# A change to a kernel

A Trainium2 kernel in Tile for eight cores. Each change is traced through the code before it is run; then its result is given, and at the end why.

## The inputs

From the reference program:

~~~python
kernel_name = 'mk_adj_resnorm_d2_adj_r2_f175dc'
_drawn_inputs = setup_float32
def setup_float32(seed: int=0):
    np.random.seed(seed)
    _w = jnp.asarray
    def _rec_inputs():
        import jax
        import jax.numpy as jnp
        _gk = jax.random.key(0)
        x = 7.22e-05 + 1 * jax.random.normal(jax.random.fold_in(_gk, 1), (4096, 256), jnp.float32)
        _w = (1.0 + jnp.arange(4096, dtype=jnp.float32)) ** (-0.5)
        _w = _w / _w.mean()
        _pij = jnp.clip(0.00195312 * _w[:, None] * _w[None, :], 0.0, 1.0)
        _a = jax.random.uniform(jax.random.fold_in(_gk, 2), (4096, 4096)) < _pij
        _a = jnp.logical_or(_a, jnp.eye(4096, dtype=bool))
        _af = _a.astype(jnp.float32)
        _af = _af * jax.random.uniform(jax.random.fold_in(_gk, 3), (4096, 4096), jnp.float32, 0.05, 1)
        adj = _af
        return (x, adj)
    x, adj = _rec_inputs()
    def _L0_gnn_setup():
        import jax, jax.numpy as jnp
        import numpy as np
        N, NFEAT, NHID = (8192, 256, 256)
        def _gc_layer(x, adj, W):
            support = adj @ x
            h = jnp.concatenate([x, support], axis=1)
            return h @ W
        key = jax.random.key(0)
        k1, k2, k3, k4 = jax.random.split(key, 4)
        x = jax.random.normal(k1, (N, NFEAT), dtype=jnp.float32)
        adj = jax.random.uniform(k2, (N, N), dtype=jnp.float32)
        stdv1 = 1.0 / np.sqrt(NHID)
        W1 = jax.random.uniform(k3, (2 * NFEAT, NHID), dtype=jnp.float32, minval=-stdv1, maxval=stdv1)
        W2 = jax.random.uniform(k4, (2 * NHID, NHID), dtype=jnp.float32, minval=-stdv1, maxval=stdv1)
        return {'x': x, 'adj': adj, 'W1': W1, 'W2': W2}
    _L0_gnn_all = _L0_gnn_setup()
    _L0_gnn_in = {k: v for k, v in _L0_gnn_all.items() if k in ('W1', 'W2')}
    del _L0_gnn_all
    def _L1_gnn_setup():
        import jax, jax.numpy as jnp
        import numpy as np
        N = 4096
        D_IN = 256
        D_OUT = 256
        EDGE_P = 0.004
        def _xavier_uniform(key, fan_in, fan_out):
            bound = np.sqrt(6.0 / (fan_in + fan_out))
            return jax.random.uniform(key, (fan_in, fan_out), jnp.float32, -bound, bound)
        key = jax.random.key(0)
        kx, ks, kw, ku = jax.random.split(key, 4)
        x = jax.random.normal(kx, (N, D_IN), dtype=jnp.float32)
        S = (jax.random.uniform(ks, (N, N), dtype=jnp.float32) < EDGE_P).astype(jnp.float32)
        W = _xavier_uniform(kw, D_IN, D_OUT)
        U = _xavier_uniform(ku, D_OUT, D_OUT)
        return {'x': x, 'S': S, 'W': W, 'U': U}
    _L1_gnn_all = _L1_gnn_setup()
    _L1_gnn_in = {k: v for k, v in _L1_gnn_all.items() if k in ('W', 'U')}
    del _L1_gnn_all
    return {'x': x, 'adj': adj, 'L0_gnn_W1': _L0_gnn_in['W1'], 'L0_gnn_W2': _L0_gnn_in['W2'], 'L1_gnn_W': _L1_gnn_in['W'], 'L1_gnn_U': _L1_gnn_in['U']}
def setup_float32(seed=0):
    import zlib
    import numpy as np
    out = dict(_drawn_inputs(seed))
    spreads = {}
    factors = {}
    for name, (base, spread) in spreads.items():
        noise = np.random.default_rng([zlib.crc32(name.encode()), seed]).standard_normal(out[name].shape)
        drawn = base * np.exp(spread * noise) if base else spread * noise
        out[name] = jnp.asarray(drawn.astype(out[name].dtype))
    for name, factor in factors.items():
        out[name] = (out[name] * factor).astype(out[name].dtype)
    return out
def setup_inputs():
    return {k: jnp.asarray(v).astype(jnp.bfloat16) for k, v in setup_float32(0).items()}
~~~

## The kernel

This version passes the check below. Lines that stand in the diff are not repeated here, as marked.

~~~python
import contextlib
import concourse.bass as bass
import concourse.tile as tile
from concourse import mybir
from concourse.masks import make_identity
BF = mybir.dt.bfloat16
# ... lines 7 to 12 stand in the diff
def input_shard_spec():
    return {"adj": (("core_a", "core_b", "hbm"), None)}
def kernel(tc, ins, outs):
    nc = tc.nc
    x, adj, out = ins["x"], ins["adj"], outs[0]
    pid_sp = nc.sync.partition_id()
    pid_dve = nc.vector.partition_id()
    with contextlib.ExitStack() as st:
        const = st.enter_context(tc.tile_pool(name="const", bufs=1))
# ... lines 22 to 28 stand in the diff
        make_identity(nc, ident[:])
        mhalf = const.tile([128, 2], F32, name="mhalf")
# ... lines 31 to 64 stand in the diff
        Am = const.tile([128, 2, 256], BF, name="Am")
# ... lines 66 to 83 stand in the diff
                nc.tensor.matmul(p[:], selfT[:, f, t * 128:(t + 1) * 128], W[:, f, :], start=(f == 0), stop=False)
# ... lines 85 to 192 stand in the diff
                    for f in range(2):
                        nc.tensor.matmul(p[:, g, :], Am[:, f, g * 128:(g + 1) * 128], x1T[:, t, f, :],
                                         start=(f == 0), stop=(f == 1))
                nc.scalar.copy(out=qT[:, t], in_=p[:])
                p = po.tile([128, 256], F32, name="hrp", tag="o")
# ... lines 198 to 224 stand in the diff
                    nc.vector.tensor_copy(out=x1T[:, t], in_=tp[:])
                    inc = cc.remote_dma_broadcast_einops(X1T[t], x1T[:, t], remote_sem=cc.sems[t],
                                                         repeat="R p f i -> S p R f i")
                    cc.wait_inc(cc.sems[t], inc, acquire=[X1T[t]])
                def hr_send(h):
# ... lines 230 to 245 stand in the diff
                q_hr(0)
                rows2(3)
                x1_send(2)
                q_hr(1)
                x1_send(3)
                q_hr(2)
# ... lines 252 to 346 stand in the diff
~~~

## The check

Each version is built for the chip and then run in the instruction-level simulator with its race detector on. The run must end, and the outputs must be finite and agree with the reference within bounds. A version can fail by a data race, a semaphore race, a deadlock, NaN or inf, wrong values, a read of memory that it has not written, or a refusal by the build. The simulator fills memory that was never written with NaN and refuses most reads of bytes that still belong to an earlier tile. Tile gives a tile its slot at its first write; tiles of one tag take their slots in the order in which the code first writes them, while other ready work may be reordered; a deadlock over slots is found when the kernel is built.

## Change 1, to the kernel above

~~~diff
--- before.py
+++ after.py
@@ -7,6 +7,7 @@
 F32 = mybir.dt.float32
 ALU = mybir.AluOpType
 ACTF = mybir.ActivationFunctionType
+ENG = mybir.EngineType
 NEG = -1.0e30
 EPS = 1e-5
 GROUPS = [list(range(8))]
@@ -22,7 +23,7 @@
         big = st.enter_context(tc.tile_pool(name="big", bufs=1))
         work = st.enter_context(tc.tile_pool(name="work", bufs=2))
         small = st.enter_context(tc.tile_pool(name="small", bufs=4))
-        pa = st.enter_context(tc.tile_pool(name="pa", bufs=4, space=bass.MemoryType.PSUM))
+        pa = st.enter_context(tc.tile_pool(name="pa", bufs=2, space=bass.MemoryType.PSUM))
         pt = st.enter_context(tc.tile_pool(name="pt", bufs=2, space=bass.MemoryType.PSUM))
         po = st.enter_context(tc.tile_pool(name="po", bufs=2, space=bass.MemoryType.PSUM))
         ident = const.tile([128, 128], BF, name="ident")
@@ -31,34 +32,18 @@
         nc.vector.memset(mhalf[:], -0.5)
         A = [big.tile([128, 2, 4096], BF, name="A%d" % h, tag="abuf", bufs=2) for h in range(2)]
         X = [big.tile([128, 16, 256], BF, name="X%d" % h, tag="xx%d" % h) for h in range(2)]
+        AT = big.tile([128, 32, 512], BF, name="AT")
+        MB = big.tile([128, 4, 4096], BF, name="MB")
+        H1p = [big.tile([128, 2, 8, 256], BF, name="H1%d" % h, tag="h1%d" % h) for h in range(2)]
+        H1 = [H1p[s // 2][:, s % 2] for s in range(4)]
+        X1p = [big.tile([128, 2, 8, 2, 128], BF, name="X1T%d" % h, tag="xx%d" % h) for h in range(2)]
+        X1T = [X1p[c // 2][:, c % 2] for c in range(4)]
+        HR = [big.tile([128, 8, 2, 256], BF, name="HR%d" % h, tag="hr%d" % h) for h in range(2)]
         xl = const.tile([128, 4, 256], BF, name="xl")
         W1 = const.tile([128, 4, 256], BF, name="W1")
         W2 = const.tile([128, 4, 256], BF, name="W2")
         Wt = const.tile([128, 2, 256], BF, name="Wt")
         Ut = const.tile([128, 2, 256], BF, name="Ut")
-        def load_a(eng, h, c0, c1):
-            eng.dma_start(out=A[h][:, :, c0:c1],
-                          in_=adj[h * 256:(h + 1) * 256, c0:c1].rearrange("(t p) j -> p t j", p=128))
-        def load_x(eng, c0, c1):
-            eng.dma_start(out=X[c0 // 2048][:, c0 % 2048 // 128:((c1 - 1) % 2048 + 1) // 128, :], in_=x[c0:c1, :].rearrange("(k p) f -> p k f", p=128))
-        with tc.manual_schedule(engines={mybir.EngineType.SP}):
-            cuts = [0, 512, 1024, 2048, 3072, 4096]
-            for c0, c1 in zip(cuts[:-1], cuts[1:]):
-                load_a(nc.sync, 0, c0, c1)
-                load_x(nc.sync, c0, c1)
-            nc.sync.dma_start(out=xl[:], in_=x[bass.ds(pid_sp * 512, 512), :].rearrange("(t p) f -> p t f", p=128))
-            nc.sync.dma_start(out=W1[:], in_=ins["L0_gnn_W1"].rearrange("(k p) f -> p k f", p=128))
-            for c in range(4):
-                load_a(nc.sync, 1, c * 1024, (c + 1) * 1024)
-            nc.sync.dma_start(out=W2[:], in_=ins["L0_gnn_W2"].rearrange("(k p) f -> p k f", p=128))
-            nc.sync.dma_start(out=Wt[:], in_=ins["L1_gnn_W"].rearrange("(k p) f -> p k f", p=128))
-            nc.sync.dma_start(out=Ut[:], in_=ins["L1_gnn_U"].rearrange("(k p) f -> p k f", p=128))
-        AT = big.tile([128, 32, 512], BF, name="AT")
-        MB = big.tile([128, 4, 4096], BF, name="MB")
-        H1 = [big.tile([128, 8, 2, 256], BF, name="H1%d" % h, tag="h1%d" % h) for h in range(2)]
-        X1p = [big.tile([128, 2, 8, 2, 128], BF, name="X1T%d" % h, tag="xx%d" % h) for h in range(2)]
-        X1T = [X1p[c // 2][:, c % 2] for c in range(4)]
-        HR = [big.tile([128, 8, 2, 256], BF, name="HR%d" % h, tag="hr%d" % h) for h in range(2)]
         UT = const.tile([128, 2, 256], BF, name="UT")
         WT = const.tile([128, 2, 256], BF, name="WT")
         V = const.tile([128, 2, 256], BF, name="V")
@@ -66,18 +51,32 @@
         y1 = const.tile([128, 4, 256], F32, name="y1")
         x1b = const.tile([128, 4, 256], BF, name="x1b")
         ob = const.tile([128, 4, 256], BF, name="ob")
-        hl = const.tile([128, 4, 256], BF, name="hl")
-        hr = const.tile([128, 4, 256], BF, name="hr")
+        hl = const.tile([128, 4, 256], BF, name="hl", tag="hl")
         xlT = const.tile([128, 2, 512], BF, name="xlT")
         hlT = const.tile([128, 2, 512], BF, name="hlT")
         x1T = const.tile([128, 4, 2, 128], BF, name="x1T")
         qT = const.tile([128, 4, 2, 128], BF, name="qT")
-        def transpose_rows(src, dst, t0, nt):
-            tp = pt.tile([128, 2, nt, 128], BF, name="tpr", tag="tp")
-            for f in range(2):
-                for t in range(nt):
-                    nc.tensor.transpose(tp[:, f, t, :], src[:, t0 + t, f * 128:(f + 1) * 128], ident[:])
-            nc.vector.tensor_copy(out=dst[:, :, t0 * 128:(t0 + nt) * 128].rearrange("p f (t i) -> p f t i", t=nt), in_=tp[:])
+        def after(inst, *others):
+            for o in others:
+                tc.add_manual_dep(inst.ins, o.ins.name, mybir.DependencyInfo(
+                    mybir.DependencyClass.Sync, mybir.DependencyReason.DATA), reason="dma order")
+        def load_at(h, c0, c1):
+            nc.sync.dma_start_transpose(out=AT[:, c0 // 128:c1 // 128, h * 256:(h + 1) * 256],
+                                        in_=adj[h * 256:(h + 1) * 256, c0:c1])
+        def load_x(c0, c1):
+            nc.sync.dma_start(out=X[c0 // 2048][:, c0 % 2048 // 128:((c1 - 1) % 2048 + 1) // 128, :],
+                              in_=x[c0:c1, :].rearrange("(k p) f -> p k f", p=128))
+        def load_w(dst, name):
+            return nc.sync.dma_start(out=dst[:], in_=ins[name].rearrange("(k p) f -> p k f", p=128))
+        with tc.manual_schedule(engines={ENG.SP}):
+            cuts = [0, 512, 1024, 2048, 3072, 4096]
+            for c0, c1 in zip(cuts[:-1], cuts[1:]):
+                load_at(0, c0, c1)
+                load_x(c0, c1)
+            nc.sync.dma_start(out=xl[:], in_=x[bass.ds(pid_sp * 512, 512), :].rearrange("(t p) f -> p t f", p=128))
+            load_w(W1, "L0_gnn_W1")
+            for c in range(4):
+                load_at(1, c * 1024, (c + 1) * 1024)
         def gc_rows(t, selfT, supT, W):
             p = po.tile([128, 256], F32, name="hrow", tag="o")
             for f in range(2):
@@ -85,108 +84,112 @@
             for f in range(2):
                 nc.tensor.matmul(p[:], supT[f], W[:, 2 + f, :], start=False, stop=(f == 1))
             return p
-        ev = [0]
-        def adj_T(h, k0, nk):
-            tp = pt.tile([128, nk, 2, 128], BF, name="tpa", tag="tp")
-            for kk in range(nk):
-                for t in range(2):
-                    nc.tensor.transpose(tp[:, kk, t, :], A[h][:, t, (k0 + kk) * 128:(k0 + kk + 1) * 128], ident[:])
-            dst = AT[:, k0:k0 + nk, h * 256:(h + 1) * 256].rearrange("p k (t i) -> p k t i", t=2)
-            ev[0] += 1
-            if ev[0] % 2:
-                nc.vector.tensor_copy(out=dst, in_=tp[:])
-            else:
-                nc.scalar.copy(out=dst, in_=tp[:])
-        def layernorm_stats(src, nt):
-            mv = small.tile([128, 2, 2], F32, name="mv")
-            for t in range(nt):
-                stats = small.tile([128, 6], F32, name="stats")
-                nc.vector.bn_stats(out=stats[:], in_=src[:, t, :])
-                nc.vector.bn_aggr(out=mv[:, t, :], in_=stats[:])
-            ve = small.tile([128, 2], F32, name="ve")
-            rstd = small.tile([128, 2], F32, name="rstd")
-            nc.gpsimd.tensor_scalar(out=ve[:, 0:nt], in0=mv[:, 0:nt, 1], scalar1=EPS, scalar2=None, op0=ALU.add)
-            nc.gpsimd.tensor_tensor(out=rstd[:, 0:nt], in0=ve[:, 0:nt], in1=mhalf[:, 0:nt], op=ALU.pow)
+        def transpose_rows(src, dst, t0, nt):
+            tp = pt.tile([128, 2, nt, 128], BF, name="tpr", tag="tp")
+            for f in range(2):
+                for t in range(nt):
+                    nc.tensor.transpose(tp[:, f, t, :], src[:, t0 + t, f * 128:(f + 1) * 128], ident[:])
+            nc.vector.tensor_copy(out=dst[:, :, t0 * 128:(t0 + nt) * 128].rearrange("p f (t i) -> p f t i", t=nt), in_=tp[:])
+        def ln_stats(src):
+            mv = small.tile([128, 2], F32, name="mv")
+            stats = small.tile([128, 6], F32, name="stats")
+            ve = small.tile([128, 1], F32, name="ve")
+            rstd = small.tile([128, 1], F32, name="rstd")
+            nc.vector.bn_stats(out=stats[:], in_=src)
+            nc.vector.bn_aggr(out=mv[:], in_=stats[:])
+            nc.gpsimd.tensor_scalar(out=ve[:], in0=mv[:, 1:2], scalar1=EPS, scalar2=None, op0=ALU.add)
+            nc.gpsimd.tensor_tensor(out=rstd[:], in0=ve[:], in1=mhalf[:, 0:1], op=ALU.pow)
             return mv, rstd
-        ENG = mybir.EngineType
+        def ln_apply(dst, src, mv, rstd):
+            nc.vector.tensor_scalar(out=dst, in0=src, scalar1=mv[:, 0:1], scalar2=rstd[:],
+                                    op0=ALU.subtract, op1=ALU.mult)
         with tc.manual_schedule(engines={ENG.PE, ENG.DVE, ENG.Activation, ENG.Pool}):
-            with tc.collective(replica_groups=GROUPS, shared_outs=[H1[0][:], H1[1][:]], sems=2) as cc:
+            with tc.collective(replica_groups=GROUPS, shared_outs=[h_[:] for h_ in H1p], sems=4) as cc:
                 acc1 = {}
-                def mm1(h, g):
-                    if g == 0:
-                        acc1[h] = [pa.tile([128, 256], F32, name="acc%d" % f, tag="acc") for f in range(2)]
-                    for k in range(g * 4, g * 4 + 4):
+                def mm1(h, k0, k1):
+                    if k0 == 0:
+                        acc1[h] = pa.tile([128, 2, 512], F32, name="acc1", tag="acc")
+                    for k in range(k0, k1):
                         for f in range(2):
-                            nc.tensor.matmul(acc1[h][f][:], X[k // 16][:, k % 16, f * 128:(f + 1) * 128],
+                            nc.tensor.matmul(acc1[h][:, f, 0:256], X[k // 16][:, k % 16, f * 128:(f + 1) * 128],
                                              AT[:, k, h * 256:(h + 1) * 256], start=(k == 0), stop=(k == 31))
                 def evac1(h):
                     s = work.tile([128, 2, 256], BF, name="supT", tag="supT")
-                    nc.vector.tensor_copy(out=s[:, 0, :], in_=acc1[h][0][:])
-                    nc.scalar.copy(out=s[:, 1, :], in_=acc1[h][1][:])
+                    nc.vector.tensor_copy(out=s[:, 0, :], in_=acc1[h][:, 0, 0:256])
+                    nc.scalar.copy(out=s[:, 1, :], in_=acc1[h][:, 1, 0:256])
                     return s
                 def rows1(h, s):
-                    for t in range(2):
-                        p = gc_rows(2 * h + t, xlT, [s[:, f, t * 128:(t + 1) * 128] for f in range(2)], W1)
-                        if t == 0:
-                            nc.vector.tensor_scalar(out=hl[:, 2 * h + t, :], in0=p[:], scalar1=0.0, scalar2=None, op0=ALU.max)
+                    for tt in range(2):
+                        t = 2 * h + tt
+                        p = gc_rows(t, xlT, [s[:, f, tt * 128:(tt + 1) * 128] for f in range(2)], W1)
+                        if tt == 0:
+                            nc.vector.tensor_scalar(out=hl[:, t, :], in0=p[:], scalar1=0.0, scalar2=None, op0=ALU.max)
                         else:
-                            nc.scalar.activation(hl[:, 2 * h + t, :], p[:], ACTF.Relu)
-                    inc = cc.remote_dma_broadcast_einops(H1[h][:], hl[:, 2 * h:2 * h + 2, :], remote_sem=cc.sems[h],
-                                                         repeat="R p t f -> S p R t f")
-                    cc.wait_inc(cc.sems[h], inc, acquire=[H1[h][:]])
-                adj_T(0, 0, 4)
-                for g in range(8):
-                    if g < 7:
-                        adj_T(0, g * 4 + 4, 4)
-                    mm1(0, g)
-                adj_T(1, 0, 4)
+                            nc.scalar.activation(hl[:, t, :], p[:], ACTF.Relu)
+                        inc = cc.remote_dma_broadcast_einops(H1[t], hl[:, t, :], remote_sem=cc.sems[t],
+                                                             repeat="R p f -> S p R f")
+                        cc.wait_inc(cc.sems[t], inc, acquire=[H1[t]])
+                mm1(0, 0, 32)
                 s0 = evac1(0)
+                mm1(1, 0, 8)
                 transpose_rows(xl, xlT, 0, 4)
-                adj_T(1, 4, 4)
-                mm1(1, 0)
                 rows1(0, s0)
-                for g in range(1, 8):
-                    if g < 7:
-                        adj_T(1, g * 4 + 4, 4)
-                    mm1(1, g)
-                    if g == 2:
-                        transpose_rows(hl, hlT, 0, 2)
+                mm1(1, 8, 32)
                 s1 = evac1(1)
-                for src, dst in ((Ut, UT), (Wt, WT)):
-                    tp = pt.tile([128, 2, 2, 128], BF, name="tpw", tag="tp")
-                    for a in range(2):
-                        for b in range(2):
-                            nc.tensor.transpose(tp[:, b, a, :], src[:, a, b * 128:(b + 1) * 128], ident[:])
-                    nc.scalar.copy(out=dst[:].rearrange("p b (a i) -> p b a i", a=2), in_=tp[:])
+                transpose_rows(hl, hlT, 0, 2)
                 rows1(1, s1)
+                last_x1 = cc.last_trigger
+                transpose_rows(hl, hlT, 2, 2)
+            with tc.manual_schedule(engines={ENG.SP}):
+                rest = [load_w(W2, "L0_gnn_W2"), load_w(Wt, "L1_gnn_W"), load_w(Ut, "L1_gnn_U")]
+                for t in range(3):
+                    for c in range(2):
+                        rest.append(nc.sync.dma_start(out=A[t // 2][:, t % 2, c * 2048:(c + 1) * 2048],
+                                                      in_=adj[t * 128:(t + 1) * 128, c * 2048:(c + 1) * 2048]))
+                after(rest[0], last_x1)
+            def wtr(src, dst):
+                tp = pt.tile([128, 2, 2, 128], BF, name="tpw", tag="tp")
+                for a in range(2):
+                    for b in range(2):
+                        nc.tensor.transpose(tp[:, b, a, :], src[:, a, b * 128:(b + 1) * 128], ident[:])
+                nc.scalar.copy(out=dst[:].rearrange("p b (a i) -> p b a i", a=2), in_=tp[:])
             def wprep(lT, rr, dst):
                 for a in range(2):
                     p = po.tile([128, 256], F32, name="wp", tag="o")
                     for b in range(2):
                         nc.tensor.matmul(p[:], lT[:, b, a * 128:(a + 1) * 128], rr[:, b, :], start=(b == 0), stop=(b == 1))
                     nc.scalar.copy(out=dst[:, a, :], in_=p[:])
+            def mask(t):
+                src = A[t // 2][:, t % 2, :] if t < 3 else A3[:]
+                nc.vector.tensor_scalar(out=MB[:, t, :], in0=src, scalar1=0.0, scalar2=NEG,
+                                        op0=ALU.is_le, op1=ALU.mult)
+                dcols = bass.ds(pid_dve * 512 + t * 128, 128)
+                tmp = work.tile([128, 128], F32, name="dtmp", tag="y", bufs=2)
+                nc.vector.tensor_tensor(out=tmp[:], in0=src[:, dcols], in1=ident[:], op=ALU.add)
+                nc.vector.tensor_scalar(out=MB[:, t, dcols], in0=tmp[:], scalar1=0.0, scalar2=NEG,
+                                        op0=ALU.is_le, op1=ALU.mult)
             acc2 = {}
-            def layer2(hs, t):
-                if hs == 0:
-                    acc2[t] = pa.tile([128, 2, 128], F32, name="acc2", tag="acc")
-                n = 0
+            def layer2(s, t):
+                if s == 0 and t % 2 == 0:
+                    acc2[t] = pa.tile([128, 2, 512], F32, name="acc2", tag="acc")
+                ac = acc2[t // 2 * 2]
                 for r in range(8):
-                    for s in range(2):
-                        for f in range(2):
-                            nc.tensor.matmul(acc2[t][:, f, :], H1[hs][:, r, s, f * 128:(f + 1) * 128],
-                                             AT[:, r * 4 + hs * 2 + s, t * 128:(t + 1) * 128],
-                                             start=(hs == 0 and n == 0), stop=(hs == 1 and n >= 30), skip_group_check=True)
-                            n += 1
+                    for f in range(2):
+                        nc.tensor.matmul(ac[:, t % 2, f * 128:(f + 1) * 128], H1[s][:, r, f * 128:(f + 1) * 128],
+                                         AT[:, r * 4 + s, t * 128:(t + 1) * 128],
+                                         start=(s == 0 and r == 0 and f == 0), stop=(s == 3 and r == 7), skip_group_check=True)
             sup2 = {}
             def evac2(t):
                 sup2[t] = work.tile([128, 2, 128], BF, name="sup2", tag="sup2")
-                nc.scalar.copy(out=sup2[t][:], in_=acc2[t][:])
+                nc.scalar.copy(out=sup2[t][:], in_=acc2[t // 2 * 2][:, t % 2, 0:256].rearrange("p (f i) -> p f i", f=2))
             lnp = {}
             def rows2(t):
                 p = gc_rows(t, hlT, [sup2[t][:, f, :] for f in range(2)], W2)
                 nc.vector.scalar_tensor_tensor(out=y1[:, t, :], in0=p[:], scalar=0.0, in1=xl[:, t, :],
                                                op0=ALU.max, op1=ALU.add)
-                lnp[t] = layernorm_stats(y1[:, t:t + 1, :], 1)
+                lnp[t] = ln_stats(y1[:, t, :])
+                ln_apply(x1b[:, t, :], y1[:, t, :], *lnp[t])
+            hr = const.tile([128, 4, 256], BF, name="hr", tag="hl")
             def q_hr(t):
                 p = po.tile([128, 2, 128], F32, name="qp", tag="o")
                 for g in range(2):
@@ -198,27 +201,38 @@
                 for f in range(2):
                     nc.tensor.matmul(p[:], x1T[:, t, f, :], Wt[:, f, :], start=(f == 0), stop=(f == 1))
                 nc.scalar.copy(out=hr[:, t, :], in_=p[:])
-            layer2(0, 0)
+            for t in range(4):
+                layer2(0, t)
+            for t in range(4):
+                layer2(1, t)
+            wtr(Ut, UT)
+            wtr(Wt, WT)
+            layer2(2, 0)
             wprep(UT, WT, V)
-            transpose_rows(hl, hlT, 2, 2)
-            layer2(0, 1)
+            layer2(2, 1)
             wprep(WT, V, Am)
-            layer2(0, 2)
-            layer2(0, 3)
-            for t in range(4):
-                nc.vector.tensor_scalar(out=MB[:, t, :], in0=A[t // 2][:, t % 2, :], scalar1=0.0, scalar2=NEG,
-                                        op0=ALU.is_le, op1=ALU.mult)
-            for t in range(4):
-                dcols = bass.ds(pid_dve * 512 + t * 128, 128)
-                tmp = work.tile([128, 128], F32, name="dtmp", tag="y", bufs=2)
-                nc.vector.tensor_tensor(out=tmp[:], in0=A[t // 2][:, t % 2, dcols], in1=ident[:], op=ALU.add)
-                nc.vector.tensor_scalar(out=MB[:, t, dcols], in0=tmp[:], scalar1=0.0, scalar2=NEG,
-                                        op0=ALU.is_le, op1=ALU.mult)
+            layer2(2, 2)
+            layer2(2, 3)
+            mask(0)
+            mask(1)
+            ms, mx, sp = {}, {}, {}
+            def scores(t, c):
+                if c == 0:
+                    ms[t] = big.tile([128, 4096], F32, name="ms", tag="abuf", bufs=2)
+                    mx[t] = small.tile([128, 4], F32, name="mx")
+                p = sp[t, c] = pa.tile([128, 8, 128], F32, name="scp", tag="acc")
+                for rr in range(2):
+                    rs = slice(rr * 4, rr * 4 + 4)
+                    for f in range(2):
+                        nc.tensor.matmul(p[:, rs, :], qT[:, t, f, :], X1T[c][:, rs, f, :], start=(f == 0), stop=(f == 1))
+            def ttr(t, c):
+                msv = ms[t][:].rearrange("p (r c i) -> p r c i", r=8, c=4)
+                mbv = MB[:, t, :].rearrange("p (r c i) -> p r c i", r=8, c=4)
+                nc.vector.tensor_tensor_reduce(
+                    out=msv[:, :, c, :], in0=sp[t, c][:], in1=mbv[:, :, c, :], scale=1.0, scalar=-3.0e38,
+                    op0=ALU.add, op1=ALU.max, accum_out=mx[t][:, c:c + 1])
             with tc.collective(replica_groups=GROUPS, shared_outs=[X1p[0][:], X1p[1][:], HR[0][:], HR[1][:]], sems=6) as cc:
                 def x1_send(t):
-                    mv, rstd = lnp[t]
-                    nc.vector.tensor_scalar(out=x1b[:, t, :], in0=y1[:, t, :], scalar1=mv[:, 0, 0:1],
-                                            scalar2=rstd[:, 0:1], op0=ALU.subtract, op1=ALU.mult)
                     tp = pt.tile([128, 2, 128], BF, name="tpx", tag="tp")
                     for f in range(2):
                         nc.tensor.transpose(tp[:, f, :], x1b[:, t, f * 128:(f + 1) * 128], ident[:])
@@ -230,16 +244,16 @@
                     inc = cc.remote_dma_broadcast_einops(HR[h][:], hr[:, 2 * h:2 * h + 2, :], remote_sem=cc.sems[4 + h],
                                                          repeat="R p t f -> S p R t f")
                     cc.wait_inc(cc.sems[4 + h], inc, acquire=[HR[h][:]])
-                layer2(1, 0)
+                layer2(3, 0)
                 evac2(0)
-                layer2(1, 1)
+                layer2(3, 1)
                 rows2(0)
                 evac2(1)
-                layer2(1, 2)
+                layer2(3, 2)
                 rows2(1)
                 evac2(2)
                 x1_send(0)
-                layer2(1, 3)
+                layer2(3, 3)
                 rows2(2)
                 evac2(3)
                 x1_send(1)
@@ -252,95 +266,106 @@
                 hr_send(0)
                 q_hr(3)
                 hr_send(1)
+                last_x2 = cc.last_trigger
+            A3 = big.tile([128, 4096], BF, name="A3", tag="h10")
+            for c in range(2):
+                ld = nc.sync.dma_start(out=A3[:, c * 2048:(c + 1) * 2048],
+                                       in_=adj[384:512, c * 2048:(c + 1) * 2048])
+                after(ld, last_x2)
             for t in range(4):
                 dg = AT[:, :, t * 128:(t + 1) * 128][:, bass.ds(pid_dve * 4 + t, 1), :].rearrange("p o i -> p (o i)")
                 nc.vector.tensor_tensor(out=dg, in0=dg, in1=ident[:], op=ALU.add)
-            ms, mx = {}, {}
-            def scores(t, c):
-                if c == 0:
-                    ms[t] = big.tile([128, 4096], F32, name="ms", tag="abuf", bufs=2)
-                    mx[t] = small.tile([128, 8], F32, name="mx")
-                msv = ms[t][:].rearrange("p (r c i) -> p r c i", r=8, c=4)
-                mbv = MB[:, t, :].rearrange("p (r c i) -> p r c i", r=8, c=4)
-                for rr in range(2):
-                    n = c * 2 + rr
-                    rs = slice(rr * 4, rr * 4 + 4)
-                    p = pa.tile([128, 4, 128], F32, name="scp", tag="acc")
-                    for f in range(2):
-                        nc.tensor.matmul(p[:], qT[:, t, f, :], X1T[c][:, rs, f, :], start=(f == 0), stop=(f == 1))
-                    nc.vector.tensor_tensor_reduce(
-                        out=msv[:, rs, c, :], in0=p[:], in1=mbv[:, rs, c, :],
-                        scale=1.0, scalar=(-3.0e38 if n == 0 else mx[t][:, n - 1:n]), op0=ALU.add, op1=ALU.max,
-                        accum_out=mx[t][:, n:n + 1])
+            mask(2)
             es, ls = {}, {}
+            PTs = {}
             def softmax(t):
+                m = small.tile([128, 1], F32, name="m")
+                nc.vector.tensor_reduce(out=m[:], in_=mx[t][:], axis=mybir.AxisListType.X, op=ALU.max)
                 nm = small.tile([128, 1], F32, name="nm")
-                nc.vector.tensor_scalar(out=nm[:], in0=mx[t][:, 7:8], scalar1=-1.0, scalar2=None, op0=ALU.mult)
+                nc.vector.tensor_scalar(out=nm[:], in0=m[:], scalar1=-1.0, scalar2=None, op0=ALU.mult)
                 e = work.tile([128, 4096], BF, name="e", tag="e")
                 l = small.tile([128, 4], F32, name="l")
                 for q in range(4):
                     nc.scalar.activation(e[:, q * 1024:(q + 1) * 1024], ms[t][:, q * 1024:(q + 1) * 1024], ACTF.Exp,
                                          bias=nm[:], accum_out=l[:, q:q + 1])
                 es[t], ls[t] = e, l
-            OBp = [big.tile([128, 2, 8, 256], BF, name="OB%d" % t, tag="h1%d" % t) for t in range(2)]
-            OB = [OBp[t // 2][:, t % 2] for t in range(4)]
-            PTs = {}
+                if t < 3:
+                    for g in range(4):
+                        PTs[t, g] = work.tile([128, 8, 128], BF, name="PT", tag="PT", bufs=5)
+                        nc.sync.dma_start_transpose(out=PTs[t, g][:], in_=e[:, g * 1024:(g + 1) * 1024])
             def tr(t, g):
-                tp = pt.tile([128, 8, 128], BF, name="tpe", tag="tp")
-                for kk in range(8):
-                    k = g * 8 + kk
-                    nc.tensor.transpose(tp[:, kk, :], es[t][:, k * 128:(k + 1) * 128], ident[:])
-                PTs[t, g] = work.tile([128, 8, 128], BF, name="PT", tag="PT", bufs=3)
-                nc.vector.tensor_tensor(out=PTs[t, g][:], in0=tp[:],
-                                        in1=AT[:, g * 8:g * 8 + 8, t * 128:(t + 1) * 128], op=ALU.mult)
+                blk = AT[:, g * 8:g * 8 + 8, t * 128:(t + 1) * 128]
+                if t < 3:
+                    src = PTs[t, g]
+                else:
+                    src = pt.tile([128, 8, 128], BF, name="tpe", tag="tp")
+                    for kk in range(8):
+                        k = g * 8 + kk
+                        nc.tensor.transpose(src[:, kk, :], es[t][:, k * 128:(k + 1) * 128], ident[:])
+                    PTs[t, g] = work.tile([128, 8, 128], BF, name="PT", tag="PT", bufs=5)
+                nc.vector.tensor_tensor(out=PTs[t, g][:], in0=src[:], in1=blk, op=ALU.mult)
             ot = {}
-            def post(t, cc):
+            def post(t):
                 rl = small.tile([128, 1], F32, name="rl")
                 ll = small.tile([128, 1], F32, name="ll")
                 nc.vector.tensor_reduce(out=ll[:], in_=ls[t][:], axis=mybir.AxisListType.X, op=ALU.add)
                 nc.vector.reciprocal(out=rl[:], in_=ll[:])
-                y = work.tile([128, 1, 256], F32, name="y", tag="y", bufs=2)
-                nc.vector.scalar_tensor_tensor(out=y[:, 0, :], in0=ot[t][:], scalar=rl[:], in1=x1b[:, t, :], op0=ALU.mult, op1=ALU.add)
-                mv, rstd = layernorm_stats(y, 1)
-                return y, mv, rstd
-            def post2(t, cc, y, mv, rstd):
-                nc.vector.tensor_scalar(out=ob[:, t, :], in0=y[:, 0, :], scalar1=mv[:, 0, 0:1], scalar2=rstd[:, 0:1],
-                                        op0=ALU.subtract, op1=ALU.mult)
+                y = work.tile([128, 256], F32, name="y", tag="y", bufs=2)
+                nc.vector.scalar_tensor_tensor(out=y[:], in0=ot[t][:], scalar=rl[:], in1=x1b[:, t, :], op0=ALU.mult, op1=ALU.add)
+                return y, ln_stats(y[:])
+            def post2(t, y, st_):
+                ln_apply(ob[:, t, :], y[:], *st_)
+            fin = contextlib.ExitStack()
+            OB = []
+            def open_out():
+                OBp = [big.tile([128, 2, 8, 256], BF, name="OB%d" % t, tag="h1%d" % t) for t in range(2)]
+                OB.extend(OBp[t // 2][:, t % 2] for t in range(4))
+                return fin.enter_context(tc.collective(replica_groups=GROUPS, shared_outs=[o_[:] for o_ in OBp], sems=4))
+            def send_out(t):
                 inc = cc.remote_dma_broadcast_einops(OB[t], ob[:, t, :], remote_sem=cc.sems[t],
                                                      repeat="R p f -> S p R f")
                 cc.wait_inc(cc.sems[t], inc, acquire=[OB[t]])
                 nc.sync.dma_start(out=out[:, :].rearrange("(r t p) f -> t p r f", t=4, p=128)[t], in_=OB[t])
-            with tc.collective(replica_groups=GROUPS, shared_outs=[o_[:] for o_ in OBp], sems=4) as cc:
-                scores(0, 0)
-                scores(1, 0)
-                scores(0, 1)
-                scores(0, 2)
-                scores(0, 3)
-                softmax(0)
-                queue = [(1, 1), (1, 2), (1, 3)] + [(t, c) for t in (2, 3) for c in range(4)]
-                def fill():
-                    if queue:
-                        t, c = queue.pop(0)
-                        scores(t, c)
-                        if c == 3:
-                            softmax(t)
-                fill()
-                tr(0, 0)
-                pend = None
-                for t in range(4):
-                    ot[t] = po.tile([128, 256], F32, name="o", tag="o")
-                    for g in range(4):
-                        if g < 3:
-                            tr(t, g + 1)
-                        elif t < 3:
-                            tr(t + 1, 0)
-                        fill()
-                        for kk in range(8):
-                            k = g * 8 + kk
-                            nc.tensor.matmul(ot[t][:], PTs[t, g][:, kk, :], HR[(k % 4) // 2][:, k // 4, k % 2, :],
-                                             start=(k == 0), stop=(k == 31))
-                        if g == 0 and t > 0:
-                            pend = post(t - 1, cc)
-                        if g == 1 and t > 0:
-                            post2(t - 1, cc, *pend)
-                post2(3, cc, *post(3, cc))
+            for t, c in ((0, 0), (0, 1), (0, 2), (0, 3)):
+                scores(t, c)
+                ttr(t, c)
+            softmax(0)
+            queue = [(t, c) for t in (1, 2, 3) for c in range(4)]
+            def fill():
+                if queue:
+                    t, c = queue.pop(0)
+                    scores(t, c)
+                    ttr(t, c)
+                    if c == 3:
+                        softmax(t)
+                        if t == 1:
+                            mask(3)
+            fill()
+            fill()
+            tr(0, 0)
+            pend = None
+            for t in range(4):
+                ot[t] = po.tile([128, 256], F32, name="o", tag="o")
+                for g in range(4):
+                    fill()
+                    if g < 3:
+                        tr(t, g + 1)
+                    elif t < 3:
+                        tr(t + 1, 0)
+                    for kk in range(8):
+                        k = g * 8 + kk
+                        nc.tensor.matmul(ot[t][:], PTs[t, g][:, kk, :], HR[(k % 4) // 2][:, k // 4, k % 2, :],
+                                         start=(k == 0), stop=(k == 31))
+                    if g == 0 and t > 0:
+                        pend = post(t - 1)
+                    if g == 1 and t > 0:
+                        post2(t - 1, *pend)
+                        if t == 2:
+                            cc = open_out()
+                            send_out(0)
+                            send_out(1)
+                        if t == 3:
+                            send_out(2)
+            post2(3, *post(3))
+            send_out(3)
+            fin.close()
~~~

### Trace

1. Hunks in order.
 - `ENG` moves up. Pool `pa` goes from 4 to 2 bufs.
 - `AT`, `MB`, `H1p`, `X1p`, `HR` are named earlier. H1 becomes four slices of two tiles with tags `h10`/`h11`.
 - TensorE `adj_T` and its copies go; `load_at` writes AT by `dma_start_transpose`.
 - `hl` and `hr` share const tag `hl`.
 - `after` adds Sync dependencies. Layer norm becomes `ln_stats` and `ln_apply`, per row tile as before.
 - `acc1`, `acc2`, `scp` become two-bank tiles. Collective 1 gets 4 semaphores and per-row sends.
 - A is loaded after collective 1, and only for t 0..2; `A3` uses tag `h10`. `mask(t)` replaces the loops.
 - `ttr` writes separate `mx` columns. PT for t<3 comes by DMA transpose, bufs=5. The output collective opens inside the loop through `fin`.

2. PSUM. `acc1` is `[128, 2, 512]` F32 = 4096 bytes = 2 banks, and `scp` `[128, 8, 128]` F32 is the same. So `pa` takes 2×2 = 4 banks, `pt` 2 (`[128,8,128]` BF = 2048 bytes) and `po` 2. That is all 8. Each matmul stays in one bank: `p[:, rs, :]` is 4×128 fp32 = 2048 bytes at offset 0 or 2048.

3. SBUF in bytes per partition.
 - big: abuf 32768, xx 16384, AT 32768, MB 32768, h1 16384, hr 16384 = 147456.
 - const: ident 256, mhalf 32, xl/W1/W2 6144, Wt/Ut 2048, UT/WT/V/Am 4096, y1 4096, x1b/ob/hl 6144, xlT/hlT/x1T/qT 8192 = 31008.
 - work: supT 2048, sup2 1024, y 2048, e 16384, PT 5×2048 = 10240, total 31744.
 - small: ten names × 4 × 32 = 1280.
 The sum is 211488. The Trainium skill's SBUF page gives about 208 KiB usable. It fits by about 1300 bytes.

4. `load_at(0, 0, 512)`: source `[256, 512]`, destination `AT[:, 0:4, 0:256]`. Block k, partition p, column i should hold `adj[i, k*128+p]`, which is what the removed `adj_T` built. The dtype is bf16, the row count a multiple of 16, the destination SBUF at 512-byte offsets, and the issuer SP. These meet the transpose limits in the Trainium skill's DMA page. Calls for h=0 cover columns 0..4096 in five cuts and for h=1 in four, so all of AT is written before `mm1` reads it.

5. Can transposes collide? All are issued from `nc.sync`, so there is one transposing stream. Against the remote sends, `rows1(0, s0)` may be issued while `load_at(1, ...)` is in flight; Tile serializes transposes with remote-DMA sends, so the cost is overlap. All nine loads precede the sends in program order and wait on nothing in the collective, so no cycle arises.

6. Layer 1. `mm1(0, 0, 32)` has f=0 and f=1 in separate banks, each with `start=(k == 0)`, so neither clears the other. `evac1` reads bank 0 on VectorE and bank 1 on ScalarE. `mm1(1, 0, 8)` uses the second slot, and the later `mm1(1, 8, 32)` continues it because only `k0 == 0` allocates. Rows 0..3 send to `H1[t]` with `cc.sems[t]`, one increment series each.

7. Does layer 2 keep its partial sums? `acc2[0]` and `acc2[2]` occupy both `pa` slots; `ac[:, t % 2]` selects one bank per t. In a bank the start flag is set only for s=0, r=0, f=0. The f=1 columns find clear bits and overwrite, then add, over s=0..3. The stop flag comes at s=3, r=7. The index `r * 4 + s` matches node row r*512+s*128, and s runs over all four. `evac2(0)` reads bank 0 while PE writes bank 1. The first `scp` waits for evac2(0) and evac2(1), the second for evac2(2) and evac2(3); both precede on ScalarE.

8. Tag `hl`: is hl still read when hr is written? hl's last readers are the sends and `transpose_rows(hl, hlT, 2, 2)`. The first write of hr is in `q_hr(0)`, later in the code, and does not feed those readers. The slot hand-over closes.

9. Tag `abuf`: A[0], A[1], then ms[0..3]. `mask(0)` and `mask(1)` read A[0]; `mask(2)` reads A[1][:,0], the only half loaded. All three precede `ttr(0, 0)` on VectorE, so ms[0] and ms[1] get free slots. ms[2] waits for softmax(0). A[1][:,1] is never read, because t=3 uses A3.

10. Tag `h10`: H1p[0], A3, OBp[0]; each is 8192 bytes. A3 is loaded after `last_x2`, when layer2 has consumed H1p[0]. `mask(0)` runs before the name A3 exists, but `if t < 3` avoids evaluating it. The fill sequence is (1,0), (1,1) before the loop, then (1,2) at t=0 g=0 and (1,3) at g=1, which runs `mask(3)`. The first `ttr(3, 0)` is at t=1 g=2, so MB[:,3] is written in time. `open_out` at t=2 g=1 follows A3's last read.

11. PT slots, counted in order of first write. softmax(0) takes 1–4. softmax(1) takes 5–8; number 8 needs PT(0,2) released by PE at t=0 g=2. softmax(2) takes 9–12; number 12 needs 7 released, through PT(1,2), whose matmul is at t=1 g=2. tr(3,0) takes 13, needing PT(1,3), read at t=1 g=3, before tr(3,0) at t=2 g=3. Number 16 at t=3 g=2 needs PT(2,2). Numbers 7, 8, 11 and 12 need matmuls that come later in the code and do not wait for these transposes; the other releases precede.

12. Could SP block VectorE? `mask(3)` waits for A3, and PT(1,3)'s transpose needs tr(0,2), which is behind mask(3). A cycle would need A3 queued behind PT(1,3). A3 is emitted earlier and needs only last_x2 and H1's release, while PT(1,3) cannot be ready until tr(0,2) has run. No cycle.

13. Softmax: each `ttr` starts at -3.0e38 and fills one of four `mx` columns, all written before the max reduce. Its operands are one PSUM and one SBUF tensor, legal for VectorE. `tr` for t<3 multiplies in place with identical patterns; for t=3 it reads PSUM `tpe`. The `e` slots are reused after their transposes.

14. Output: `open_out` rebinds `cc` before `send_out(0)`. post2(0) ran at t=1 and post2(1) just before; send_out(2) and send_out(3) follow their post2. Rows 0..3 use sems 0..3. The out stores sit after every DMA transpose in program order, and each waits for the arrivals that `cc.wait_inc` acquires for `OB[t]`, from peers that reach the same point. How `cc.last_trigger` is defined is not printed; its use as a Sync target is consistent in both places.

15. No fault was followed to a failure. The riskiest access is A3 in the slot between H1p[0] and OBp[0], closed by `after(ld, last_x2)`, the slot release and mask(3) preceding `open_out`. Next come the thin SBUF margin and the many transposes beside collectives. The forecast is a pass.

Verdict before the run: it passes the check (chance of passing: 71 in 100).

### Result

The version passed the check.

## Why change 1 passed

A near version deadlocked:

~~~text
concourse.bass_interp.DeadlockException: Deadlock detected!
Tile OB0_825 (needed by I-827, InstRemoteDMABroadcastHostgenTriggerAnt from kernel.py::320) is waiting for a slot of tag 'h10' of pool 'big' (bufs=1); all of that tag's slots are held by A3_814.
If the tiles on a line above must be live at the same time, raise bufs= for their tag or give some of them another tag.
Core 0, ins I-828, InstRegisterAlu from kernel.py::320 deadlocked waiting for instruction I-827, InstRemoteDMABroadcastHostgenTriggerAnt from kernel.py::320 to start in instruction I-828
[cut]
~~~

From that version to this one:

~~~diff
--- before.py
+++ after.py
@@ -294,6 +294,4 @@
                         PTs[t, g] = work.tile([128, 8, 128], BF, name="PT", tag="PT", bufs=5)
                         nc.sync.dma_start_transpose(out=PTs[t, g][:], in_=e[:, g * 1024:(g + 1) * 1024])
-            OBp = [big.tile([128, 2, 8, 256], BF, name="OB%d" % t, tag="h1%d" % t) for t in range(2)]
-            OB = [OBp[t // 2][:, t % 2] for t in range(4)]
             def tr(t, g):
                 blk = AT[:, g * 8:g * 8 + 8, t * 128:(t + 1) * 128]
@@ -318,49 +316,56 @@
             def post2(t, y, st_):
                 ln_apply(ob[:, t, :], y[:], *st_)
-            with tc.collective(replica_groups=GROUPS, shared_outs=[o_[:] for o_ in OBp], sems=4) as cc:
-                def send_out(t):
-                    inc = cc.remote_dma_broadcast_einops(OB[t], ob[:, t, :], remote_sem=cc.sems[t],
-                                                         repeat="R p f -> S p R f")
-                    cc.wait_inc(cc.sems[t], inc, acquire=[OB[t]])
-                    nc.sync.dma_start(out=out[:, :].rearrange("(r t p) f -> t p r f", t=4, p=128)[t], in_=OB[t])
-                for t, c in ((0, 0), (0, 1), (0, 2), (0, 3)):
+            fin = contextlib.ExitStack()
+            OB = []
+            def open_out():
+                OBp = [big.tile([128, 2, 8, 256], BF, name="OB%d" % t, tag="h1%d" % t) for t in range(2)]
+                OB.extend(OBp[t // 2][:, t % 2] for t in range(4))
+                return fin.enter_context(tc.collective(replica_groups=GROUPS, shared_outs=[o_[:] for o_ in OBp], sems=4))
+            def send_out(t):
+                inc = cc.remote_dma_broadcast_einops(OB[t], ob[:, t, :], remote_sem=cc.sems[t],
+                                                     repeat="R p f -> S p R f")
+                cc.wait_inc(cc.sems[t], inc, acquire=[OB[t]])
+                nc.sync.dma_start(out=out[:, :].rearrange("(r t p) f -> t p r f", t=4, p=128)[t], in_=OB[t])
+            for t, c in ((0, 0), (0, 1), (0, 2), (0, 3)):
+                scores(t, c)
+                ttr(t, c)
+            softmax(0)
+            queue = [(t, c) for t in (1, 2, 3) for c in range(4)]
+            def fill():
+                if queue:
+                    t, c = queue.pop(0)
                     scores(t, c)
                     ttr(t, c)
-                softmax(0)
-                queue = [(t, c) for t in (1, 2, 3) for c in range(4)]
-                def fill():
-                    if queue:
-                        t, c = queue.pop(0)
-                        scores(t, c)
-                        ttr(t, c)
-                        if c == 3:
-                            softmax(t)
-                            if t == 1:
-                                mask(3)
-                fill()
-                fill()
-                tr(0, 0)
-                pend = None
-                for t in range(4):
-                    ot[t] = po.tile([128, 256], F32, name="o", tag="o")
-                    for g in range(4):
-                        fill()
-                        if g < 3:
-                            tr(t, g + 1)
-                        elif t < 3:
-                            tr(t + 1, 0)
-                        for kk in range(8):
-                            k = g * 8 + kk
-                            nc.tensor.matmul(ot[t][:], PTs[t, g][:, kk, :], HR[(k % 4) // 2][:, k // 4, k % 2, :],
-                                             start=(k == 0), stop=(k == 31))
-                        if g == 0 and t > 0:
-                            pend = post(t - 1)
-                        if g == 1 and t > 0:
-                            post2(t - 1, *pend)
-                            if t == 2:
-                                send_out(0)
-                                send_out(1)
-                            if t == 3:
-                                send_out(2)
-                post2(3, *post(3))
-                send_out(3)
+                    if c == 3:
+                        softmax(t)
+                        if t == 1:
+                            mask(3)
+            fill()
+            fill()
+            tr(0, 0)
+            pend = None
+            for t in range(4):
+                ot[t] = po.tile([128, 256], F32, name="o", tag="o")
+                for g in range(4):
+                    fill()
+                    if g < 3:
+                        tr(t, g + 1)
+                    elif t < 3:
+                        tr(t + 1, 0)
+                    for kk in range(8):
+                        k = g * 8 + kk
+                        nc.tensor.matmul(ot[t][:], PTs[t, g][:, kk, :], HR[(k % 4) // 2][:, k // 4, k % 2, :],
+                                         start=(k == 0), stop=(k == 31))
+                    if g == 0 and t > 0:
+                        pend = post(t - 1)
+                    if g == 1 and t > 0:
+                        post2(t - 1, *pend)
+                        if t == 2:
+                            cc = open_out()
+                            send_out(0)
+                            send_out(1)
+                        if t == 3:
+                            send_out(2)
+            post2(3, *post(3))
+            send_out(3)
+            fin.close()
~~~

The likeliest break is tag `h10`, one slot passed from `H1p[0]` to `A3` to `OBp[0]`. Tile gives a slot at first write, in code order, and a slot comes back only after its holder's last reader. `A3`'s last reader is `mask(3)`.

Here `cc = open_out()` runs at t=2, g=1. The fills are (1,0) and (1,1) before the loop, (1,2) at t=0 g=0 and (1,3) at t=0 g=1, where `mask(3)` is issued. So `A3` is finished in code order before anything needs `OBp[0]`.

The near version entered `with tc.collective(replica_groups=GROUPS, shared_outs=[o_[:] for o_ in OBp], sems=4) as cc:` before the first `fill()`. The message says I-827, a broadcast trigger instruction, needs `OB0_825` while `A3_814` holds `h10`. It names kernel.py::320, which by the hunk header is that `with` line, so opening the collective already claims the buffer. I-828 then waits for I-827 to start.

The rest of the cycle is cut. Likely `mask(3)`, written later, could not run past the blocked opening. The `send_out` calls stand at the same places in both versions, which shows that the opening decides. That a slot is given at first write, in code order, is stated by the check; that opening claims it comes from the message.

The trace in hindsight. Step 10 decided it: "`open_out` at t=2 g=1 follows A3's last read", which the recount confirms. It did not say that opening, rather than `send_out`, takes the slot. The result settles, for build and simulator only, that the memory summed in step 3 fits, that the PT slots of step 11 do not deadlock and that the cycle asked about in step 12 does not arise; it does not confirm the exact figure of 211488 bytes. Step 4 took the destination layout of `dma_start_transpose` from the removed `adj_T`, and step 14 left `cc.last_trigger` unseen; the pass supports both uses. A run on a chip is not run.

To carry over. When a collective's `shared_outs` tile reuses the slot of another tile, check that the collective is opened, not merely sent on, after the last reader of the tile that holds the slot.
